# A change to a kernel

A Trainium2 kernel in raw Bass. Each change is traced through the code before it is run; then its result is given, and at the end why.

## The inputs

From the reference program:

~~~python
kernel_name = 'mk_gnn_ffn_d1_gnn_r64_172ed7'
~~~

The reference program's inputs, by name, type and shape:

~~~text
x: float32 [128, 768]
src: int32 [4096]
dst: int32 [4096]
L0_gnn_W1: float32 [768, 6144]
L0_gnn_a_src1: float32 [8, 768]
L0_gnn_a_dst1: float32 [8, 768]
L0_gnn_b1: float32 [6144]
L0_gnn_W2: float32 [6144, 768]
L0_gnn_a_src2: float32 [1, 768]
L0_gnn_a_dst2: float32 [1, 768]
L0_gnn_b2: float32 [768]
L0_ffn_Wg: float32 [768, 8]
L0_ffn_bg: float32 [8]
L0_ffn_W1: float32 [8, 768, 3072]
L0_ffn_b1: float32 [8, 3072]
L0_ffn_W2: float32 [8, 3072, 768]
L0_ffn_b2: float32 [8, 768]
L0_ffn_Wv: float32 [768]
L0_ffn_bv: float32 []
L0_ffn_Wm: float32 [768]
L0_ffn_bm: float32 []
L0_ffn_Wo: float32 [2, 768]
L0_ffn_bo: float32 [768]
L0_ffn_bk_scale: float32 []
~~~

## The kernel

This version passes the check below. Parts that the changes do not touch are left out, as marked.

~~~python
import concourse.bass as bass
from concourse import mybir
from contextlib import ExitStack
P = 128
N = 128
D = 768
HEADS = 8
EDGES = 4096
EXPERTS = 8
HID = 3072
KT = D // P
HB = D // 2
QU = HID // D
CAP = 64
ROUNDS = EXPERTS
SLOTS = 8
GRAINS = 4
KEEP = 12
EPS = 1e-5
VMAX = 3.0
FCLAMP = 10.0
NEG = -1e30
FAR = 1e18
GROUP = 4
GNN_HALVES = 2 * 2 * HEADS
ROUND_HALVES = 2 * 2 * QU
UNITS = [("up", 0), ("up", 1), ("down", 0), ("up", 2), ("down", 1), ("up", 3), ("down", 2), ("down", 3)]
def gnn_moe_kernel(nc, x, src, dst, gw1, gas1, gad1, gb1, gw2, gas2, gad2, gb2,
                   wg, bg, w1, b1, w2, b2, wv, bv, wm, bm, wo, bo, bks, out):
    f32, f32r, bf16, i32 = mybir.dt.float32, mybir.dt.float32r, mybir.dt.bfloat16, mybir.dt.int32
    ALU, ACT = mybir.AluOpType, mybir.ActivationFunctionType
    AX = mybir.AxisListType.X
    V, S, G, T = nc.vector, nc.scalar, nc.gpsimd, nc.tensor
    ctx = ExitStack()
    with ctx:
        ctx.enter_context(nc.allow_non_contiguous_dma(reason="the gate's columns, 768 words each"))
        def sem(name):
            return ctx.enter_context(nc.semaphore(name))
        base = (nc.sbuf_base + 31) // 32 * 32
        ctx.enter_context(nc.sbuf_tensor("slab", [P, (nc.sbuf_usable_end - base - 64) // 4], f32))
        top = [base]
        def size(shape, dt):
            n = 2 if dt == bf16 else 4
            for s in shape[1:]:
                n *= s
            return (n + 31) // 32 * 32
        def place(name, shape, dt=f32):
            t = nc.alloc_sbuf_tensor_at(name, shape, dt, offset=top[0])
            top[0] += size(shape, dt)
            return t
        def region(tenants):
            first, end, got = top[0], top[0], []
            for tensors in tenants:
                top[0] = first
                got += [place(*t) for t in tensors]
                end = max(end, top[0])
            top[0] = end
            return got
        raw = place("raw", [P, SLOTS, 3, D])
        h_sb, whi, wlo = region([
            [("h_sb", [P, HEADS, D])],
            [("whi", [P, GRAINS, 3, HB], f32r), ("wlo", [P, GRAINS, 3, HB], f32r)]])
        (src_hot, dst_hot, eluT, gathered, upper, biased, active, hidden,
         y_sb, ffn, place_now, place_T) = region([
             [("src_hot", [P, 8, P], bf16), ("dst_hot", [P, 8, P], bf16)],
             [("eluT", [P, HEADS * KT, P])],
             [("gathered", [P, KT, P], f32r), ("upper", [P, 2, D]), ("biased", [P, KT, CAP]),
              ("active", [P, KT, CAP]), ("hidden", [P, 2, KT, P], f32r), ("y_sb", [P, D]),
              ("ffn", [P, D]), ("place_now", [P, P]), ("place_T", [P, P])]])
        rows, cf_d, cf_u, cf_t, v_row, alt, alt_i, g_rows = region([
            [("rows", [1, 2, D])],
            [("cf_d", [1, N, 4]), ("cf_u", [1, N + 1, 4]), ("cf_t", [1, 16]), ("v_row", [1, P]),
             ("alt", [1, 2, P]), ("alt_i", [1, P], i32), ("g_rows", [1, 6, P])]])
        att_rows, wo_rows, wv_rows = region([
            [("att_rows", [P, 2, 2, D])],
            [("wo_rows", [P, 2, D]), ("wv_rows", [P, D])]])
        att2_rows = place("att2_rows", [P, 2, D])
        bias_rows = place("bias_rows", [P, 2, D])
        x_sb = place("x_sb", [P, D])
        x1 = place("x1", [P, D])
        xc = place("xc", [P, D])
        xn = place("xn", [P, D])
# ... lines 83 to 91 left out
        free_i = place("free_i", [P, P], i32)
        part_i = place("part_i", [P, 1], i32)
        free_f = place("free_f", [P, P])
        part_f = place("part_f", [P, 1])
        ident = place("ident", [P, P])
# ... lines 97 to 100 left out
        ones = place("ones", [P, P])
# ... lines 102 to 112 left out
        bk_c = place("bk_c", [P, 1])
# ... lines 114 to 122 left out
        best8 = place("best8", [P, EXPERTS])
        rank = place("rank", [P, EXPERTS + 2])
        over = place("over", [P, EXPERTS])
        route_f = place("route_f", [P, 2])
        route = place("route", [P, 2], i32)
        score_row = place("score_row", [1, 2, P])
        top16 = place("top16", [1, 16])
        keep = place("keep", [P, 1])
        feats = place("feats", [P, 2])
        assert top[0] <= nc.sbuf_usable_end, (top[0], nc.sbuf_usable_end)
        ps = ctx.enter_context(nc.psum_tensor("ps", [P, 8, 512], f32))
        def col(i, n=1):
            return small[:, i:i + n]
        SUM, MEAN, VAR, RSTD, MX, SS, RS = 0, 1, 2, 3, 4, 12, 20
        TOPP, NEGZ, SCORE, THR, VCOL, SMAX, IDX = 28, 29, 30, 31, 32, 33, 34
        raw_in = [sem(f"raw_in{i}") for i in range(SLOTS)]
        used = sem("used")
        x_in, edges_in, small_in = sem("x_in"), sem("edges_in"), sem("small_in")
        row_in = sem("row_in")
        spread = sem("spread")
        iota_done, pool_ones = sem("iota_done"), sem("pool_ones")
        dve_step = sem("dve_step")
# ... lines 145 to 159 left out
                                                          sem("thr_ready"), sem("thr_done"))
        hi_ready, lo_ready, lo_pool = sem("hi_ready"), sem("lo_ready"), sem("lo_pool")
        upper_ready = sem("upper_ready")
        turned, biased_ready, gelu_done, hidden_ready = (sem("turned"), sem("biased_ready"),
                                                         sem("gelu_done"), sem("hidden_ready"))
        y_ready, scattered, ffn_added = sem("y_ready"), sem("scattered"), sem("ffn_added")
        place_ready, place_turned, place_T_ready = (sem("place_ready"), sem("place_turned"),
                                                    sem("place_T_ready"))
        gather_done, gathered_ready = sem("gather_done"), sem("gathered_ready")
        v_ready, v_turned, g_ready, g_turned = sem("v_ready"), sem("v_turned"), sem("g_ready"), sem("g_turned")
        cf_step = sem("cf_step")
        final_ready, out_done = sem("final_ready"), sem("out_done")
        def used_in(r, pos):
            return GRAINS * (2 * HEADS + 2 * QU * r + pos)
        def blocks(t):
            return t.rearrange("p (b c) -> p b c", b=2)
        block = ctx.enter_context(nc.Block())
        @block.sync
        def _(sp):
            def gnn_half(n):
                unit, half = n // 2, n % 2
                if unit < HEADS:
                    rows_ = gw1[half * 3 * P:(half + 1) * 3 * P, unit * D:(unit + 1) * D]
                else:
                    at = (unit - HEADS) * D + half * 3 * P
                    rows_ = gw2[at:at + 3 * P, :]
                return rows_.rearrange("(k p) c -> p k c", p=P)
# ... lines 187 to 213 left out
        def _(pool):
# ... lines 215 to 217 left out
            def fetch(i):
                for j in range(2):
                    pool.dma_start(rows[0:1, j, :], pairs[i][j]).then_inc(row_in, 16)
            G.iota(free_i[:, :], pattern=[[1, P]], base=0, channel_multiplier=0).then_inc(iota_done, 1)
            G.iota(part_i[:, :], pattern=[[0, 1]], base=0, channel_multiplier=1).then_inc(iota_done, 1)
            G.memset(half_pow[:, :], -0.5).then_inc(pool_ones, 1)
            fetch(0)
            pool.wait_ge(var_ready, 1)
            pool.wait_ge(pool_ones, 1)
            G.tensor_tensor(col(RSTD), col(VAR), half_pow[:, :], ALU.pow).then_inc(rstd_ready, 1)
            for i in range(len(pairs)):
                pool.wait_ge(row_in, 32 * (i + 1))
                if 2 <= i < HEADS:
                    pool.wait_ge(alpha_used, i - 1)
                if i < HEADS:
                    target = att_rows[:, i % 2, :, :]
                    n = 2
                else:
                    target = targets[i - HEADS]
                    if target is wo_rows:
                        pool.wait_ge(alpha_used, HEADS)
                    n = 1 if i == len(pairs) - 1 else 2
                    target = target[:, :].unsqueeze(1) if n == 1 else target[:, :, :]
                G.partition_broadcast(target.rearrange("p a c -> p (a c)"),
                                      rows[0:1, 0:n, :].rearrange("p a c -> p (a c)")).then_inc(spread, 1)
                if i + 1 < len(pairs):
                    pool.wait_ge(spread, i + 1)
                    fetch(i + 1)
            pool.wait_ge(var_ready, 2)
            G.tensor_tensor(col(RSTD), col(VAR), half_pow[:, :], ALU.pow).then_inc(rstd_ready, 1)
            def round_(r):
                for pos in range(2 * QU):
                    slot = (2 * pos + 1) % SLOTS
                    pool.wait_ge(hi_ready, GRAINS * (2 * QU * r + pos) + 4)
                    G.tensor_tensor(wlo[:, 3, :, :], raw[:, slot, :, HB:D], whi[:, 3, :, :].bitcast(f32),
                                    ALU.subtract).then_inc(lo_pool, 1)
            pool.wait_ge(route_ready, 1)
            rounds = pool.value_load(route[0:1, 0:1], min_val=ROUNDS, max_val=ROUNDS + 1)
            with pool.Fori(0, rounds) as r:
                round_(r)
        @block.scalar
        def _(act):
# ... lines 260 to 278 left out
            def take_head(h):
                act.wait_ge(used, GRAINS * (h + 1))
                b = 2 * (h % 2)
                S.copy(blocks(h_sb[:, h, :]), ps[:, b:b + 2, 0:HB]).then_inc(h_ready, 1)
            def exponents(a, n):
                act.wait_ge(att_shift, a + 1)
                S.activation(att_p[:, 0:n, :], att_e[:, 0:n, :], ACT.Exp).then_inc(att_exp, 1)
            def elu_exponent(k):
                act.wait_ge(elu_in, k + 1)
                S.activation(elu_e[:, k % 2, :, :], elu_e[:, k % 2, :, :], ACT.Exp).then_inc(elu_exp, 1)
# ... lines 289 to 299 left out
            for k in range(8, 16):
                elu_exponent(k)
            act.wait_ge(used, GRAINS * 2 * HEADS)
            S.copy(blocks(h2_sb[:, :]), ps[:, 0:2, 0:HB]).then_inc(h2_ready, 1)
            exponents(2, 1)
            act.wait_ge(gate_in, 1)
            S.activation(prob[:, :], prob[:, :], ACT.Exp)
            S.activation(col(SCORE), logit[:, EXPERTS:EXPERTS + 1], ACT.Exp, scale=-1.0).then_inc(gate_exp, 1)
            act.wait_ge(rank_done, 1)
            act.wait_ge(place_ready, 1)
            S.copy(hot_T[:, :], ps[0:EXPERTS, 7, 128:256]).then_inc(hot_T_ready, 1)
            def round_(r):
                def split_high(pos, grains):
                    for j in grains:
                        half, b = j // 2, j % 2
                        slot = (2 * pos + half) % SLOTS
                        if b == 0:
                            act.wait_ge(raw_in[slot], 16 * (GNN_HALVES // SLOTS + 2 * r + (2 * pos + half) // SLOTS + 1))
                        act.wait_ge(used, used_in(r, pos - 1) + j + 1)
                        S.copy(whi[:, j, :, :], raw[:, slot, :, b * HB:(b + 1) * HB]).then_inc(hi_ready, 1)
                def take_upper(q):
                    act.wait_ge(used, used_in(r, UNITS.index(("up", q)) + 1))
                    b = 2 * (q % 2)
                    S.copy(blocks(upper[:, q % 2, :]), ps[:, b:b + 2, 0:HB]).then_inc(upper_ready, 1)
                def gelu(q):
                    act.wait_ge(biased_ready, QU * r + q + 1)
                    S.activation(active[:, :, :], biased[:, :, :], ACT.Gelu_apprx_tanh).then_inc(gelu_done, 1)
                for pos, (kind, q) in enumerate(UNITS):
                    if kind == "up":
                        split_high(pos, range(GRAINS))
                        if q == 0:
                            act.wait_ge(place_turned, r + 1)
                            S.copy(place_T[:, :], ps[:, 5, HB:512]).then_inc(place_T_ready, 1)
                        if 1 <= q:
                            take_upper(q - 1)
                    else:
                        split_high(pos, range(2))
                        gelu(q)
                        split_high(pos, range(2, GRAINS))
                        if q == QU - 2:
                            take_upper(QU - 1)
                act.wait_ge(used, used_in(r, 2 * QU))
                S.copy(blocks(y_sb[:, :]), ps[:, 6:8, 0:HB]).then_inc(y_ready, 1)
            act.wait_ge(route_ready, 1)
            rounds = act.value_load(route[0:1, 0:1], min_val=ROUNDS, max_val=ROUNDS + 1)
            with act.Fori(0, rounds) as r:
                round_(r)
        @block.vector
        def _(dve):
            steps = [0]
            def step(ins):
                steps[0] += 1
                ins.then_inc(dve_step, 1)
                dve.wait_ge(dve_step, steps[0])
# ... lines 354 to 363 left out
            step(V.tensor_scalar(ident[:, :], free_f[:, :], part_f[:, :], None, ALU.is_equal))
            V.tensor_tensor(fold[:, :], ident[:, 0:CAP], ident[:, CAP:2 * CAP], ALU.add).then_inc(consts, 1)
            def normalise(source, i):
                step(V.tensor_scalar(col(MEAN), col(SUM), 1.0 / D, None, ALU.mult))
                step(V.tensor_scalar(xc[:, :], source[:, :], col(MEAN), None, ALU.subtract))
                step(V.tensor_tensor_reduce(out=xn[:, :], in0=xc[:, :], in1=xc[:, :], scale=1.0, scalar=0.0,
                                            op0=ALU.mult, op1=ALU.add, accum_out=col(SS)))
                V.tensor_scalar(col(VAR), col(SS), 1.0 / D, EPS, ALU.mult, ALU.add).then_inc(var_ready, 1)
                dve.wait_ge(rstd_ready, i)
                V.tensor_scalar(xn[:, :], xc[:, :], col(RSTD), None, ALU.mult).then_inc(xn_ready, 1)
            def take_xT(i):
                dve.wait_ge(xT_done, i)
                V.tensor_copy(xT[:, :, :].rearrange("p (b k) t -> p b (k t)", b=2),
                              ps[:, 5:7, 0:HB]).then_inc(xT_ready, 1)
# ... lines 378 to 394 left out
            def head_alpha(h):
                dve.wait_ge(h_ready, h + 1)
                dve.wait_ge(spread, h + 1)
                for j in range(2):
                    dot = V.tensor_tensor_reduce(out=xc[:, :], in0=h_sb[:, h, :], in1=att_rows[:, h % 2, j, :],
                                                 scale=1.0, scalar=0.0, op0=ALU.mult, op1=ALU.add,
                                                 accum_out=alpha[:, j, h:h + 1])
                    if j == 0:
                        step(dot)
                dot.then_inc(alpha_used, 1)
                dve.wait_ge(alpha_used, h + 1)
            def attention(a, n, dst_alpha, turned_at):
                R = ps[:, 4, 0:n * P].rearrange("p (h s) -> p h s", h=n)
# ... lines 408 to 413 left out
                step(V.reduce_max(col(MX, n), e, AX))
                V.tensor_tensor(e, e, col(MX, n).unsqueeze(2).to_broadcast(shape), ALU.subtract).then_inc(att_shift, 1)
                dve.wait_ge(att_exp, a + 1)
                step(V.tensor_tensor(p, p, counts[:, :].unsqueeze(1).to_broadcast(shape), ALU.mult))
                step(V.reduce_sum(col(SS, n), p, AX))
                step(V.reciprocal(col(RS, n), col(SS, n)))
                V.tensor_tensor(p, p, col(RS, n).unsqueeze(2).to_broadcast(shape), ALU.mult).then_inc(att_prob, 1)
                dve.wait_ge(att_turned, a + 1)
                V.tensor_copy(att_T[:, 0:n, :].rearrange("p h s -> p (h s)"), turned_at).then_inc(att_ready, 1)
            def elu(k):
# ... lines 424 to 428 left out
                step(V.tensor_tensor(y, ps[:, 5 + k % 2, 0:HB].rearrange("p (j t) -> p j t", j=3),
                                     gb1_T[:, 3 * k:3 * k + 3].unsqueeze(2).to_broadcast(shape), ALU.add))
                V.tensor_scalar(e, y, 0.0, None, ALU.min).then_inc(elu_in, 1)
                step(V.tensor_scalar(y, y, 0.0, None, ALU.max))
                if k % 8:
                    elu_out(k - 1)
            def elu_out(k):
                dve.wait_ge(elu_exp, k + 1)
                V.scalar_tensor_tensor(out=eluT[:, 3 * k:3 * k + 3, :], in0=elu_e[:, k % 2, :, :], scalar=-1.0,
                                       in1=elu_y[:, k % 2, :, :], op0=ALU.add, op1=ALU.add).then_inc(elu_ready, 1)
            for h in range(4):
                head_alpha(h)
            head_alpha(4)
            attention(0, GROUP, alpha[:, 1, 0:GROUP], ps[:, 4, 0:512])
            head_alpha(5)
            head_alpha(6)
            dve.wait_ge(bias_ready, 1)
            for k in range(4):
                elu(k)
            head_alpha(7)
            for k in range(4, 8):
                elu(k)
            elu_out(7)
            dve.wait_ge(spread, HEADS + 2)
            V.tensor_tensor(x1[:, :], x_sb[:, :], bias_rows[:, 0, :], ALU.add)
            attention(1, GROUP, alpha[:, 1, GROUP:2 * GROUP], ps[:, 4, 0:512])
# ... lines 455 to 457 left out
            dve.wait_ge(h2_ready, 1)
            dve.wait_ge(spread, HEADS + 1)
            for j in range(2):
                dot = V.tensor_tensor_reduce(out=xc[:, :], in0=h2_sb[:, :],
# ... lines 462 to 465 left out
            dot.then_inc(alpha_used, 1)
            dve.wait_ge(alpha_used, HEADS + 1)
            attention(2, 1, alpha2[:, 1, :], ps[:, 4, P:2 * P])
            dve.wait_ge(out2_done, 1)
# ... lines 470 to 475 left out
            step(V.reduce_max(col(SMAX), logit[:, 0:EXPERTS], AX))
            V.tensor_scalar(prob[:, :], logit[:, 0:EXPERTS], col(SMAX), None, ALU.subtract).then_inc(gate_in, 1)
            dve.wait_ge(gate_exp, 1)
            step(V.reduce_sum(col(SS), prob[:, :], AX))
# ... lines 480 to 484 left out
            step(V.tensor_reduce(col(IDX), best8[:, :], AX, ALU.min))
            V.tensor_scalar(hot[:, :], e8[:, :], col(IDX), None, ALU.is_equal).then_inc(onehot_ready, 1)
            dve.wait_ge(rank_done, 1)
            V.tensor_scalar(over[:, :], ps[:, 7, 24:32], float(CAP), None, ALU.is_gt)
# ... lines 489 to 491 left out
            V.tensor_scalar(place_now[:, :], slot_no[:, :, :].rearrange("p a j -> p (a j)"), rank[:, 0:1],
                            None, ALU.is_equal).then_inc(place_ready, 1)
            V.reduce_sum(route_f[:, 0:1], over[:, :], AX)
            step(V.tensor_tensor_reduce(out=best8[:, :], in0=over[:, :], in1=free_f[:, 0:EXPERTS], scale=1.0,
# ... lines 496 to 502 left out
            def take_gathered(r_done, bank):
                dve.wait_ge(gather_done, r_done)
                view = ps[:, bank, 0:HB].rearrange("p (k j) -> p k j", k=KT)
                V.tensor_copy(gathered[:, :, 0:CAP], view).then_inc(gathered_ready, 1)
                dve.wait_ge(gathered_ready, 2 * r_done - 1)
                V.tensor_tensor(gathered[:, :, CAP:P], view, gathered[:, :, 0:CAP].bitcast(f32),
                                ALU.subtract).then_inc(gathered_ready, 1)
            take_gathered(1, 6)
            step(V.tensor_tensor(b1_over[:, :, :], b1_T[:, 0:EXPERTS, :],
                                 over[:, :].unsqueeze(2).to_broadcast([P, EXPERTS, QU * KT]), ALU.mult))
            step(V.reduce_sum(b1_T[:, EXPERTS, :], b1_over[:, :, :].rearrange("p e j -> p j e"), AX))
            step(V.tensor_scalar(col(SCORE), col(SCORE), 1.0, None, ALU.add))
            V.reciprocal(col(SCORE), col(SCORE)).then_inc(score_ready, 1)
            dve.wait_ge(score_turned, 1)
            step(V.tensor_copy(score_row[:, 0, :], ps[0:1, 7, 256:384]))
            step(V.max(top16[:, 0:8], score_row[:, 0, :]))
            step(V.match_replace(out=score_row[:, 1, :], in_to_replace=top16[:, 0:8],
                                 in_values=score_row[:, 0, :], imm_value=-1.0))
            V.max(top16[:, 8:16], score_row[:, 1, :]).then_inc(thr_ready, 1)
            dve.wait_ge(thr_done, 1)
            V.tensor_scalar(keep[:, :], col(SCORE), ps[:, 7, 32:33], None, ALU.is_ge)
            dve.wait_ge(small_in, 16 * 10)
            V.scalar_tensor_tensor(out=x1[:, :], in0=bias_rows[:, 1, :], scalar=bk_c[:, :], in1=x1[:, :],
                                   op0=ALU.mult, op1=ALU.add)
            def add_ffn(n):
                dve.wait_ge(scattered, n)
                dve.wait_ge(ffn_added, n)
                V.tensor_tensor(blocks(ffn[:, :]), ps[:, 4:6, 0:HB], blocks(ffn[:, :]),
                                ALU.add).then_inc(ffn_added, 1)
            def round_(r):
                unit0 = 2 * QU * r
                def split_low(pos, grains):
                    for j in grains:
                        half, b = j // 2, j % 2
                        slot = (2 * pos + half) % SLOTS
                        dve.wait_ge(hi_ready, GRAINS * (unit0 + pos) + j + 1)
                        V.tensor_tensor(wlo[:, j, :, :], raw[:, slot, :, b * HB:(b + 1) * HB],
                                        whi[:, j, :, :].bitcast(f32), ALU.subtract).then_inc(lo_ready, 1)
                def add_bias(q):
                    dve.wait_ge(turned, QU * r + q + 1)
                    V.tensor_tensor(biased[:, :, :], ps[:, 4, 0:HB].rearrange("p (k j) -> p k j", k=KT),
                                    b1_T[:, bass.ds(r, 1), q * KT:(q + 1) * KT].rearrange("p o k -> p (o k)")
                                    .unsqueeze(2).to_broadcast([P, KT, CAP]),
                                    ALU.add).then_inc(biased_ready, 1)
                def split_hidden(q):
                    dve.wait_ge(gelu_done, QU * r + q + 1)
                    V.tensor_copy(hidden[:, q % 2, :, 0:CAP], active[:, :, :]).then_inc(hidden_ready, 1)
                    dve.wait_ge(hidden_ready, 2 * (QU * r + q) + 1)
                    V.tensor_tensor(hidden[:, q % 2, :, CAP:P], active[:, :, :],
                                    hidden[:, q % 2, :, 0:CAP].bitcast(f32), ALU.subtract).then_inc(hidden_ready, 1)
                for pos, (kind, q) in enumerate(UNITS):
                    if kind == "up":
                        split_low(pos, range(3))
                        if q == 0:
                            add_ffn(r + 1)
                            dve.wait_ge(place_turned, r + 1)
                            V.tensor_scalar(place_now[:, :], slot_no[:, :, :].rearrange("p a j -> p (a j)"),
                                            rank[:, bass.ds(r + 1, 1)], None, ALU.is_equal).then_inc(place_ready, 1)
                    else:
                        split_low(pos, range(1))
                        add_bias(q)
                        split_low(pos, range(1, 2))
                        split_hidden(q)
                        split_low(pos, range(2, 3))
                        if q == QU - 2:
                            take_gathered(r + 2, 5)
            dve.wait_ge(route_ready, 1)
            rounds = dve.value_load(route[0:1, 0:1], min_val=ROUNDS, max_val=ROUNDS + 1)
            with dve.Fori(0, rounds) as r:
                round_(r)
            dve.wait_ge(scattered, rounds + 1)
            dve.wait_ge(ffn_added, rounds + 1)
            step(V.tensor_tensor(blocks(ffn[:, :]), ps[:, 4:6, 0:HB], blocks(ffn[:, :]), ALU.add))
            dve.wait_ge(spread, HEADS + 4)
            step(V.tensor_scalar(ffn[:, :], ffn[:, :], col(TOPP), None, ALU.mult))
            step(V.tensor_tensor_reduce(out=xc[:, :], in0=ffn[:, :], in1=wv_rows[:, :], scale=1.0, scalar=0.0,
                                        op0=ALU.mult, op1=ALU.add, accum_out=col(VCOL)))
            step(V.tensor_tensor(col(VCOL), col(VCOL), bv_c[:, :], ALU.add))
            V.tensor_scalar(col(VCOL), col(VCOL), VMAX, -VMAX, ALU.min, ALU.max).then_inc(v_ready, 1)
            V.tensor_tensor(x1[:, :], x1[:, :], ffn[:, :], ALU.add)
            V.tensor_scalar(alt_i[:, :], free_i[0:1, :], 1, None, ALU.bitwise_and)
            V.memset(cf_d[:, :, :], 1.0)
            step(V.memset(cf_u[:, 0, :], 0.0))
            V.memset(cf_u[:, 0, 0:1], FAR)
            step(V.memset(cf_u[:, 0, 2:3], FAR))
            step(V.tensor_copy(alt[:, 0, :], alt_i[:, :]))
            step(V.tensor_scalar(alt[:, 1, :], alt[:, 0, :], -2.0, 1.0, ALU.mult, ALU.add))
            dve.wait_ge(v_turned, 1)
            step(V.tensor_copy(v_row[:, :], ps[0:1, 7, 0:P]))
            V.tensor_tensor(cf_d[:, :, 0], v_row[:, :], alt[:, 1, :], ALU.mult)
            step(V.tensor_tensor(cf_d[:, :, 2], v_row[:, ::-1], alt[:, 1, :], ALU.mult))
            CF_UNROLL, CF_OPS = 4, 5
            with dve.Fori(0, N // CF_UNROLL) as i:
                for k in range(CF_UNROLL):
                    at = i * CF_UNROLL + k
                    u = cf_u[:, bass.ds(at, 1), :].rearrange("p o (d c) -> p (o d) c", d=2)
                    nxt = cf_u[:, bass.ds(at + 1, 1), :].rearrange("p o (d c) -> p (o d) c", d=2)
                    dd = cf_d[:, bass.ds(at, 1), :].rearrange("p o (d c) -> p (o d) c", d=2)
                    sq = cf_t[:, 0:4].rearrange("p (d c) -> p d c", d=2)
                    ops = [
                        lambda: V.tensor_tensor(sq, u, u, ALU.mult),
                        lambda: V.tensor_tensor(cf_t[:, 4:6], sq[:, :, 0], sq[:, :, 1], ALU.add),
                        lambda: V.reciprocal(cf_t[:, 6:8], cf_t[:, 4:6]),
                        lambda: V.tensor_tensor(cf_t[:, 8:12].rearrange("p (d c) -> p d c", d=2), u,
                                                cf_t[:, 6:8].unsqueeze(2).to_broadcast([1, 2, 2]), ALU.mult),
                        lambda: V.tensor_tensor(nxt, cf_t[:, 8:12].rearrange("p (d c) -> p d c", d=2), dd, ALU.add),
                    ]
                    for o, op in enumerate(ops):
                        op().then_inc(cf_step, 1)
                        dve.wait_ge(cf_step, i * (CF_UNROLL * CF_OPS) + k * CF_OPS + o + 1)
            g = [g_rows[:, n, :] for n in range(6)]
            step(V.tensor_tensor(g[0], cf_u[:, 1:N + 1, 0], cf_d[:, :, 0], ALU.subtract))
            step(V.tensor_tensor(g[0], g[0], alt[:, 1, :], ALU.mult))
            step(V.tensor_tensor(g[1], cf_u[:, N:0:-1, 2], alt[:, 1, ::-1], ALU.mult))
            step(V.tensor_tensor(g[0], g[0], g[1], ALU.add))
            step(V.tensor_tensor(g[1], cf_u[:, 1:N + 1, 1], cf_u[:, N:0:-1, 3], ALU.add))
            step(V.tensor_scalar(g[1], g[1], -1.0, None, ALU.add))
            V.tensor_tensor(g[2], g[0], g[0], ALU.mult)
            step(V.tensor_tensor(g[3], g[1], g[1], ALU.mult))
            step(V.tensor_tensor(g[2], g[2], g[3], ALU.add))
            step(V.reciprocal(g[3], g[2]))
            V.tensor_tensor(g[4], g[0], g[3], ALU.mult)
            V.tensor_tensor(g[5], g[1], g[3], ALU.mult).then_inc(g_ready, 1)
            dve.wait_ge(g_turned, 1)
            step(V.tensor_scalar(feats[:, :], ps[:, 7, 40:42], keep[:, :], FCLAMP, ALU.mult, ALU.min))
            step(V.tensor_scalar(feats[:, :], feats[:, :], -FCLAMP, bk_c[:, :], ALU.max, ALU.mult))
            step(V.scalar_tensor_tensor(out=x1[:, :], in0=wo_rows[:, 0, :], scalar=feats[:, 0:1], in1=x1[:, :],
                                        op0=ALU.mult, op1=ALU.add))
            V.scalar_tensor_tensor(out=xc[:, :], in0=wo_rows[:, 1, :], scalar=feats[:, 1:2], in1=x1[:, :],
                                   op0=ALU.mult, op1=ALU.add).then_inc(final_ready, 1)
        @block.tensor
        def _(pe):
            def turn_x(i):
                pe.wait_ge(xn_ready, i)
                for k in range(KT):
                    last = T.transpose(ps[:, 5 + k // 3, (k % 3) * P:(k % 3 + 1) * P], xn[:, k * P:(k + 1) * P],
                                       ident[:, :])
                last.then_inc(xT_done, 1)
            pe.wait_ge(consts, 1)
# ... lines 642 to 656 left out
            def raw_ready(n):
                pe.wait_ge(raw_in[n % SLOTS], 16 * (n // SLOTS + 1))
# ... lines 659 to 670 left out
            def scores(a, n, source):
                if a:
                    pe.wait_ge(att_ready, a)
                for h in range(n):
                    last = T.matmul(ps[:, 4, h * P:(h + 1) * P], source(h).to_broadcast([P, P]), ident[:, :],
                                    start=True, stop=True)
                last.then_inc(att_scores, 1)
            def turn_weights(a, n, first):
                pe.wait_ge(att_prob, a + 1)
                for h in range(n):
                    last = T.transpose(ps[:, 4, first + h * P:first + (h + 1) * P], att_p[:, h, :], ident[:, :])
                last.then_inc(att_turned, 1)
# ... lines 683 to 715 left out
            for k in range(4, 8):
                aggregate(k)
            pe.wait_ge(h_ready, HEADS - 1)
            head_down(0)
            pe.wait_ge(alpha_used, HEADS)
            scores(1, GROUP, lambda h: alpha[:, 0, GROUP + h:GROUP + h + 1])
            head_down(1)
# ... lines 723 to 729 left out
            for h in range(4, HEADS):
                head_down(h)
            pe.wait_ge(alpha_used, HEADS + 1)
            scores(2, 1, lambda h: alpha2[:, 0, :])
            turn_weights(2, 1, P)
# ... lines 735 to 748 left out
            T.matmul(ps[:, 7, 24:32], ones[:, :], hot[:, :], start=True, stop=True)
            T.transpose(ps[0:EXPERTS, 7, 128:256], hot[:, :], ident[:, :]).then_inc(rank_done, 1)
            def gather(bank):
                for k in range(KT):
                    last = T.matmul(ps[:, bank, k * CAP:(k + 1) * CAP], xn[:, k * P:(k + 1) * P],
                                    place_now[:, 0:CAP], start=True, stop=True)
                last.then_inc(gather_done, 1)
# ... lines 756 to 762 left out
            pe.wait_ge(score_ready, 1)
            T.matmul(ps[0:1, 7, 256:384], col(SCORE), ident[:, :], start=True, stop=True).then_inc(score_turned, 1)
            pe.wait_ge(thr_ready, 1)
            T.matmul(ps[:, 7, 32:33], ones[0:1, :], top16[0:1, KEEP - 1:KEEP], start=True,
                     stop=True).then_inc(thr_done, 1)
            def round_(r):
                unit0 = 2 * QU * r
                def stream(pos, stationary, bank, first, last_):
                    for j in range(GRAINS):
                        half, b = j // 2, j % 2
                        if j < 3:
                            pe.wait_ge(lo_ready, 3 * (unit0 + pos) + j + 1)
                        else:
                            pe.wait_ge(lo_pool, unit0 + pos + 1)
                        for k in range(3):
                            for part in (whi, wlo):
                                last = T.matmul(ps[:, bank + b, 0:HB], stationary[:, 3 * half + k, :],
                                                part[:, j, k, :],
                                                start=(first and half == 0 and k == 0 and part is whi),
                                                stop=(last_ and half == 1 and k == 2 and part is wlo))
                        last.then_inc(used, 1)
                for pos, (kind, q) in enumerate(UNITS):
                    if kind == "up":
                        if q == 0:
                            pe.wait_ge(gathered_ready, 2 * r + 2)
                        stream(pos, gathered, 2 * (q % 2), True, True)
                        if q == 0:
                            pe.wait_ge(ffn_added, r + 2)
                            T.transpose(ps[:, 5, HB:512], place_now[:, :], ident[:, :]).then_inc(place_turned, 1)
                        if q == QU - 1:
                            pe.wait_ge(place_ready, r + 2)
                            pe.wait_ge(place_T_ready, r + 1)
                            gather(5)
                    else:
                        pe.wait_ge(upper_ready, QU * r + q + 1)
                        for k in range(KT):
                            last = T.matmul(ps[:, 4, k * CAP:(k + 1) * CAP], upper[:, q % 2, k * P:(k + 1) * P],
                                            fold[:, :], start=True, stop=True)
                        last.then_inc(turned, 1)
                        pe.wait_ge(hidden_ready, 2 * (QU * r + q + 1))
                        stream(pos, hidden[:, q % 2, :, :], 6, q == 0, q == QU - 1)
                pe.wait_ge(y_ready, r + 1)
                pe.wait_ge(gathered_ready, 2 * r + 4)
                for b in range(2):
                    last = T.matmul(ps[:, 4 + b, 0:HB], place_T[:, :], y_sb[:, b * HB:(b + 1) * HB],
                                    start=True, stop=True)
                last.then_inc(scattered, 1)
            pe.wait_ge(route_ready, 1)
            rounds = pe.value_load(route[0:1, 0:1], min_val=ROUNDS, max_val=ROUNDS + 1)
            with pe.Fori(0, rounds) as r:
                round_(r)
            pe.wait_ge(v_ready, 1)
            T.matmul(ps[0:1, 7, 0:P], col(VCOL), ident[:, :], start=True, stop=True).then_inc(v_turned, 1)
            pe.wait_ge(g_ready, 1)
            for n in range(2):
                last = T.matmul(ps[:, 7, 40 + n:41 + n], g_rows[0:1, 4 + n, :], ones[0:1, 0:1],
                                start=True, stop=True)
            last.then_inc(g_turned, 1)
_SHAPES = {
    "x": (N, D), "src": (EDGES,), "dst": (EDGES,), "L0_gnn_W1": (D, HEADS * D), "L0_gnn_a_src1": (HEADS, D),
    "L0_gnn_a_dst1": (HEADS, D), "L0_gnn_b1": (HEADS * D,), "L0_gnn_W2": (HEADS * D, D),
    "L0_gnn_a_src2": (1, D), "L0_gnn_a_dst2": (1, D), "L0_gnn_b2": (1, D), "L0_ffn_Wg": (D, EXPERTS),
    "L0_ffn_bg": (1, EXPERTS), "L0_ffn_W1": (EXPERTS, D, HID), "L0_ffn_b1": (EXPERTS, HID),
    "L0_ffn_W2": (EXPERTS, HID, D), "L0_ffn_b2": (EXPERTS, D), "L0_ffn_Wv": (1, D), "L0_ffn_bv": (1, 1),
    "L0_ffn_Wm": (D, 1), "L0_ffn_bm": (1, 1), "L0_ffn_Wo": (2, D), "L0_ffn_bo": (1, D),
    "L0_ffn_bk_scale": (1, 1),
}
def kernel(**inputs):
# ... lines 831 to 836 left out
    for name, shape in _SHAPES.items():
        a = _np.ascontiguousarray(inputs[name]).reshape(shape)
        arrays[f"in_{name}"] = a
        args.append(nc.dram_tensor(f"in_{name}", shape, _mybir.dt.from_np(a.dtype), kind="ExternalInput").ap())
    out = nc.dram_tensor("out", (N, D), _mybir.dt.float32, kind="ExternalOutput").ap()
# ... lines 842 to 845 left out
~~~

## The check

Each version is built for the chip and then run in the instruction-level simulator with its race detector on. The run must end, and the outputs must be finite and agree with the reference within bounds. A version can fail by a data race, a semaphore race, a deadlock, NaN or inf, wrong values, a read of memory that it has not written, or a refusal by the build. The simulator fills memory that was never written with NaN and refuses most reads of bytes that still belong to an earlier tile.

## Change 1, to the kernel above

~~~diff
--- before.py
+++ after.py
@@ -21,6 +21,11 @@
 FCLAMP = 10.0
 NEG = -1e30
 FAR = 1e18
+CL = 8
+CH = N // CL
+BACK = 32
+CP = BACK + CH
+CHUNK_SCALE = 2.3 ** -CL
 GROUP = 4
 GNN_HALVES = 2 * 2 * HEADS
 ROUND_HALVES = 2 * 2 * QU
@@ -67,10 +72,15 @@
              [("gathered", [P, KT, P], f32r), ("upper", [P, 2, D]), ("biased", [P, KT, CAP]),
               ("active", [P, KT, CAP]), ("hidden", [P, 2, KT, P], f32r), ("y_sb", [P, D]),
               ("ffn", [P, D]), ("place_now", [P, P]), ("place_T", [P, P])]])
-        rows, cf_d, cf_u, cf_t, v_row, alt, alt_i, g_rows = region([
-            [("rows", [1, 2, D])],
-            [("cf_d", [1, N, 4]), ("cf_u", [1, N + 1, 4]), ("cf_t", [1, 16]), ("v_row", [1, P]),
-             ("alt", [1, 2, P]), ("alt_i", [1, P], i32), ("g_rows", [1, 6, P])]])
+        (rows, cf_w, cf_v, cf_t, cf_m, cf_mm, cf_s, cf_x, cf_n, cf_p, cf_b, cf_y, cf_th, cf_q, cf_r, cf_a,
+         cf_d, cf_c, cf_g, cf_e, cf_f) = region([
+             [("rows", [1, 2, D])],
+             [("cf_w", [CP, CL + 2, 4 * (CL + 2)]), ("cf_v", [CP, CL]), ("cf_t", [CP, 4 * (CL + 2)]),
+              ("cf_m", [CP, CH, 16]), ("cf_mm", [2, CH, 16]), ("cf_s", [2, CH, 4]), ("cf_x", [2, 4, 4]),
+              ("cf_n", [2, CH]), ("cf_p", [CP, CH, 4]), ("cf_b", [CP, 4]), ("cf_y", [CP, CL + 1, 2, 4]),
+              ("cf_th", [CP, CL + 1, 2]), ("cf_q", [CP, 3, CL, 2]), ("cf_r", [CP, CL]), ("cf_a", [CP, CL, 2]),
+              ("cf_d", [CH, CL, 2]), ("cf_c", [CH, CL, 2]), ("cf_g", [CH, CL, 2]), ("cf_e", [CH, CL]),
+              ("cf_f", [P, CL, 2])]])
         att_rows, wo_rows, wv_rows = region([
             [("att_rows", [P, 2, 2, D])],
             [("wo_rows", [P, 2, D]), ("wv_rows", [P, D])]])
@@ -129,6 +139,20 @@
         top16 = place("top16", [1, 16])
         keep = place("keep", [P, 1])
         feats = place("feats", [P, 2])
+        shifted_i = place("shifted_i", [P, 4], i32)
+        shifted = place("shifted", [P, 4])
+        wide_i = place("wide_i", [P, 2, P], i32)
+        wide = place("wide", [P, 2, P])
+        to_forward = place("to_forward", [P, CP])
+        to_back = place("to_back", [P, CP])
+        step_mask = place("step_mask", [P, CL])
+        own_step = place("own_step", [P, CL])
+        v_steps = place("v_steps", [P, CL])
+        own_chunk = place("own_chunk", [CP, CH])
+        direction = place("direction", [CP, 2])
+        to_chunks = place("to_chunks", [2, CP])
+        turn_back = place("turn_back", [CP, CH])
+        to_nodes = place("to_nodes", [CH, P])
         assert top[0] <= nc.sbuf_usable_end, (top[0], nc.sbuf_usable_end)
         ps = ctx.enter_context(nc.psum_tensor("ps", [P, 8, 512], f32))
         def col(i, n=1):
@@ -166,8 +190,8 @@
         place_ready, place_turned, place_T_ready = (sem("place_ready"), sem("place_turned"),
                                                     sem("place_T_ready"))
         gather_done, gathered_ready = sem("gather_done"), sem("gathered_ready")
-        v_ready, v_turned, g_ready, g_turned = sem("v_ready"), sem("v_turned"), sem("g_ready"), sem("g_turned")
-        cf_step = sem("cf_step")
+        v_ready, v_turned = sem("v_ready"), sem("v_turned")
+        cf_init, cf_ready, cf_moved = sem("cf_init"), sem("cf_ready"), sem("cf_moved")
         final_ready, out_done = sem("final_ready"), sem("out_done")
         def used_in(r, pos):
             return GRAINS * (2 * HEADS + 2 * QU * r + pos)
@@ -245,6 +269,17 @@
                     fetch(i + 1)
             pool.wait_ge(var_ready, 2)
             G.tensor_tensor(col(RSTD), col(VAR), half_pow[:, :], ALU.pow).then_inc(rstd_ready, 1)
+            pool.wait_ge(spread, len(pairs))
+            G.memset(cf_w[:, 0:2, :], 0.0).then_inc(cf_init, 1)
+            G.memset(cf_s[:, 0, :], 0.0).then_inc(cf_init, 1)
+            G.memset(cf_d[:, :, 1], -1.0)
+            pool.wait_ge(cf_init, 2)
+            for at in range(2):
+                for row, sign in ((0, 1.0), (1, 1.0), (2, -1.0), (3, -1.0)):
+                    first = 4 * row + 2 * at + row % 2
+                    G.memset(cf_w[:, at, first::16], sign)
+            G.memset(cf_s[:, 0, 0:1], 1.0 / FAR)
+            G.memset(cf_s[:, 0, 2:3], 1.0).then_inc(cf_init, 1)
             def round_(r):
                 for pos in range(2 * QU):
                     slot = (2 * pos + 1) % SLOTS
@@ -340,6 +375,7 @@
                             take_upper(QU - 1)
                 act.wait_ge(used, used_in(r, 2 * QU))
                 S.copy(blocks(y_sb[:, :]), ps[:, 6:8, 0:HB]).then_inc(y_ready, 1)
+            S.preload_act_table(ACT.Gelu_apprx_tanh)
             act.wait_ge(route_ready, 1)
             rounds = act.value_load(route[0:1, 0:1], min_val=ROUNDS, max_val=ROUNDS + 1)
             with act.Fori(0, rounds) as r:
@@ -436,6 +472,27 @@
                 dve.wait_ge(elu_exp, k + 1)
                 V.scalar_tensor_tensor(out=eluT[:, 3 * k:3 * k + 3, :], in0=elu_e[:, k % 2, :, :], scalar=-1.0,
                                        in1=elu_y[:, k % 2, :, :], op0=ALU.add, op1=ALU.add).then_inc(elu_ready, 1)
+            V.tensor_scalar(shifted_i[:, 0:1], part_i[:, :], 3, None, ALU.logical_shift_right)
+            V.tensor_scalar(shifted_i[:, 1:2], part_i[:, :], CL - 1, None, ALU.bitwise_and)
+            V.tensor_scalar(shifted_i[:, 2:3], part_i[:, :], CH - 1, None, ALU.bitwise_and)
+            V.tensor_scalar(wide_i[:, 0, :], free_i[:, :], 3, None, ALU.logical_shift_right)
+            V.tensor_scalar(wide_i[:, 1, :], free_i[:, :], 5, None, ALU.logical_shift_right)
+            V.memset(to_forward[:, :], 0.0)
+            step(V.memset(to_back[:, :], 0.0))
+            V.tensor_copy(wide[:, :, :], wide_i[:, :, :])
+            step(V.tensor_copy(shifted[:, 0:3], shifted_i[:, 0:3]))
+            step(V.tensor_scalar(shifted[:, 3:4], shifted[:, 0:1], -1.0, float(CH - 1), ALU.mult, ALU.add))
+            V.tensor_scalar(to_forward[:, 0:CH], free_f[:, 0:CH], shifted[:, 0:1], None, ALU.is_equal)
+            V.tensor_scalar(to_back[:, BACK:CP], free_f[:, 0:CH], shifted[:, 3:4], None, ALU.is_equal)
+            V.tensor_scalar(step_mask[:, :], free_f[:, 0:CL], shifted[:, 1:2], None, ALU.is_equal)
+            V.tensor_scalar(own_chunk[:, :], free_f[0:CP, 0:CH], shifted[0:CP, 2:3], CHUNK_SCALE,
+                            ALU.is_equal, ALU.mult)
+            V.tensor_scalar(direction[:, 0:1], part_f[0:CP, :], float(CH), None, ALU.is_lt)
+            V.tensor_scalar(direction[:, 1:2], part_f[0:CP, :], float(BACK), None, ALU.is_ge)
+            V.tensor_scalar(to_chunks[:, :], wide[0:2, 1, 0:CP], part_f[0:2, :], None, ALU.is_equal)
+            V.tensor_scalar(turn_back[BACK:CP, :], free_f[BACK:CP, 0:CH], part_f[BACK:CP, :], None, ALU.add)
+            step(V.tensor_scalar(to_nodes[:, :], wide[0:CH, 0, :], part_f[0:CH, :], None, ALU.is_equal))
+            V.tensor_scalar(turn_back[BACK:CP, :], turn_back[BACK:CP, :], float(CP - 1), None, ALU.is_equal)
             for h in range(4):
                 head_alpha(h)
             head_alpha(4)
@@ -520,7 +577,10 @@
                                  in_values=score_row[:, 0, :], imm_value=-1.0))
             V.max(top16[:, 8:16], score_row[:, 1, :]).then_inc(thr_ready, 1)
             dve.wait_ge(thr_done, 1)
-            V.tensor_scalar(keep[:, :], col(SCORE), ps[:, 7, 32:33], None, ALU.is_ge)
+            step(V.tensor_scalar(keep[:, :], col(SCORE), ps[:, 7, 32:33], None, ALU.is_ge))
+            V.tensor_scalar(own_step[:, :], step_mask[:, :], keep[:, :], None, ALU.mult)
+            dve.wait_ge(spread, HEADS + 3)
+            V.tensor_scalar(wo_rows[:, 1, :], wo_rows[:, 1, :], -1.0, None, ALU.mult)
             dve.wait_ge(small_in, 16 * 10)
             V.scalar_tensor_tensor(out=x1[:, :], in0=bias_rows[:, 1, :], scalar=bk_c[:, :], in1=x1[:, :],
                                    op0=ALU.mult, op1=ALU.add)
@@ -578,54 +638,63 @@
             step(V.tensor_tensor_reduce(out=xc[:, :], in0=ffn[:, :], in1=wv_rows[:, :], scale=1.0, scalar=0.0,
                                         op0=ALU.mult, op1=ALU.add, accum_out=col(VCOL)))
             step(V.tensor_tensor(col(VCOL), col(VCOL), bv_c[:, :], ALU.add))
-            V.tensor_scalar(col(VCOL), col(VCOL), VMAX, -VMAX, ALU.min, ALU.max).then_inc(v_ready, 1)
+            step(V.tensor_scalar(col(VCOL), col(VCOL), VMAX, -VMAX, ALU.min, ALU.max))
+            V.tensor_scalar(v_steps[:, :], step_mask[:, :], col(VCOL), None, ALU.mult).then_inc(v_ready, 1)
             V.tensor_tensor(x1[:, :], x1[:, :], ffn[:, :], ALU.add)
-            V.tensor_scalar(alt_i[:, :], free_i[0:1, :], 1, None, ALU.bitwise_and)
-            V.memset(cf_d[:, :, :], 1.0)
-            step(V.memset(cf_u[:, 0, :], 0.0))
-            V.memset(cf_u[:, 0, 0:1], FAR)
-            step(V.memset(cf_u[:, 0, 2:3], FAR))
-            step(V.tensor_copy(alt[:, 0, :], alt_i[:, :]))
-            step(V.tensor_scalar(alt[:, 1, :], alt[:, 0, :], -2.0, 1.0, ALU.mult, ALU.add))
+            dve.wait_ge(cf_init, 3)
             dve.wait_ge(v_turned, 1)
-            step(V.tensor_copy(v_row[:, :], ps[0:1, 7, 0:P]))
-            V.tensor_tensor(cf_d[:, :, 0], v_row[:, :], alt[:, 1, :], ALU.mult)
-            step(V.tensor_tensor(cf_d[:, :, 2], v_row[:, ::-1], alt[:, 1, :], ALU.mult))
-            CF_UNROLL, CF_OPS = 4, 5
-            with dve.Fori(0, N // CF_UNROLL) as i:
-                for k in range(CF_UNROLL):
-                    at = i * CF_UNROLL + k
-                    u = cf_u[:, bass.ds(at, 1), :].rearrange("p o (d c) -> p (o d) c", d=2)
-                    nxt = cf_u[:, bass.ds(at + 1, 1), :].rearrange("p o (d c) -> p (o d) c", d=2)
-                    dd = cf_d[:, bass.ds(at, 1), :].rearrange("p o (d c) -> p (o d) c", d=2)
-                    sq = cf_t[:, 0:4].rearrange("p (d c) -> p d c", d=2)
-                    ops = [
-                        lambda: V.tensor_tensor(sq, u, u, ALU.mult),
-                        lambda: V.tensor_tensor(cf_t[:, 4:6], sq[:, :, 0], sq[:, :, 1], ALU.add),
-                        lambda: V.reciprocal(cf_t[:, 6:8], cf_t[:, 4:6]),
-                        lambda: V.tensor_tensor(cf_t[:, 8:12].rearrange("p (d c) -> p d c", d=2), u,
-                                                cf_t[:, 6:8].unsqueeze(2).to_broadcast([1, 2, 2]), ALU.mult),
-                        lambda: V.tensor_tensor(nxt, cf_t[:, 8:12].rearrange("p (d c) -> p d c", d=2), dd, ALU.add),
-                    ]
-                    for o, op in enumerate(ops):
-                        op().then_inc(cf_step, 1)
-                        dve.wait_ge(cf_step, i * (CF_UNROLL * CF_OPS) + k * CF_OPS + o + 1)
-            g = [g_rows[:, n, :] for n in range(6)]
-            step(V.tensor_tensor(g[0], cf_u[:, 1:N + 1, 0], cf_d[:, :, 0], ALU.subtract))
-            step(V.tensor_tensor(g[0], g[0], alt[:, 1, :], ALU.mult))
-            step(V.tensor_tensor(g[1], cf_u[:, N:0:-1, 2], alt[:, 1, ::-1], ALU.mult))
-            step(V.tensor_tensor(g[0], g[0], g[1], ALU.add))
-            step(V.tensor_tensor(g[1], cf_u[:, 1:N + 1, 1], cf_u[:, N:0:-1, 3], ALU.add))
-            step(V.tensor_scalar(g[1], g[1], -1.0, None, ALU.add))
-            V.tensor_tensor(g[2], g[0], g[0], ALU.mult)
-            step(V.tensor_tensor(g[3], g[1], g[1], ALU.mult))
-            step(V.tensor_tensor(g[2], g[2], g[3], ALU.add))
-            step(V.reciprocal(g[3], g[2]))
-            V.tensor_tensor(g[4], g[0], g[3], ALU.mult)
-            V.tensor_tensor(g[5], g[1], g[3], ALU.mult).then_inc(g_ready, 1)
-            dve.wait_ge(g_turned, 1)
-            step(V.tensor_scalar(feats[:, :], ps[:, 7, 40:42], keep[:, :], FCLAMP, ALU.mult, ALU.min))
-            step(V.tensor_scalar(feats[:, :], feats[:, :], -FCLAMP, bk_c[:, :], ALU.max, ALU.mult))
+            step(V.tensor_copy(cf_v[:, :], ps[0:CP, 7, 0:CL]))
+            V.tensor_copy(cf_d[:, :, 0], cf_v[0:CH, :])
+            for i in range(CL):
+                n = 4 * (CL + 1 - i)
+                step(V.tensor_tensor(cf_t[:, 0:n], cf_w[:, i + 1, 4:4 + n], cf_w[:, i, 0:n], ALU.subtract))
+                step(V.scalar_tensor_tensor(out=cf_w[:, i + 2, 0:n], in0=cf_w[:, i + 1, 0:n],
+                                            scalar=cf_v[:, i:i + 1], in1=cf_t[:, 0:n], op0=ALU.mult, op1=ALU.add))
+            V.tensor_tensor(cf_m[:, :, :].rearrange("p c (a b) -> p c a b", a=2),
+                            cf_w[:, CL:CL + 2, 0:8].unsqueeze(1).to_broadcast([CP, CH, 2, 8]),
+                            own_chunk[:, :].unsqueeze(2).unsqueeze(3).to_broadcast([CP, CH, 2, 8]),
+                            ALU.mult).then_inc(cf_ready, 1)
+            dve.wait_ge(cf_moved, 1)
+            step(V.tensor_copy(cf_mm[:, :, :], ps[0:2, 7, 0:16 * CH].rearrange("p (c m) -> p c m", c=CH)))
+            for c in range(CH - 1):
+                step(V.tensor_tensor(cf_x[:, :, :], cf_mm[:, c, :].rearrange("p (a b) -> p a b", a=4),
+                                     cf_s[:, c, :].unsqueeze(1).to_broadcast([2, 4, 4]), ALU.mult))
+                step(V.reduce_sum(cf_s[:, c + 1, :], cf_x[:, :, :], AX))
+            step(V.tensor_reduce(cf_n[:, :], cf_s[:, :, :], AX, ALU.max, apply_absolute_value=True))
+            step(V.reciprocal(cf_n[:, :], cf_n[:, :]))
+            V.tensor_tensor(cf_s[:, :, :], cf_s[:, :, :], cf_n[:, :].unsqueeze(2).to_broadcast([2, CH, 4]),
+                            ALU.mult).then_inc(cf_ready, 1)
+            dve.wait_ge(cf_moved, 2)
+            step(V.tensor_tensor(cf_p[:, :, :], ps[0:CP, 7, 0:4 * CH].rearrange("p (c m) -> p c m", c=CH),
+                                 own_chunk[:, :].unsqueeze(2).to_broadcast([CP, CH, 4]), ALU.mult))
+            step(V.reduce_sum(cf_b[:, :], cf_p[:, :, :].rearrange("p c m -> p m c"), AX))
+            step(V.tensor_tensor(cf_y[:, :, :, :], cf_w[:, 1:CL + 2, 0:8].rearrange("p s (a b) -> p s a b", a=2),
+                                 cf_b[:, :].unsqueeze(1).unsqueeze(1).to_broadcast([CP, CL + 1, 2, 4]), ALU.mult))
+            step(V.reduce_sum(cf_th[:, :, :], cf_y[:, :, :, :], AX))
+            tx, ty = cf_th[:, 1:CL + 1, :], cf_th[:, 0:CL, :]
+            V.tensor_tensor(cf_q[:, 0, :, :], ty, ty, ALU.mult)
+            V.tensor_tensor(cf_q[:, 1, :, :], tx, ty, ALU.mult)
+            step(V.tensor_tensor(cf_q[:, 2, :, :], tx[:, :, ::-1], ty, ALU.mult))
+            V.reduce_sum(cf_r[:, :], cf_q[:, 0, :, :], AX)
+            V.reduce_sum(cf_a[:, :, 0], cf_q[:, 1, :, :], AX)
+            step(V.tensor_tensor(cf_a[:, :, 1], cf_q[:, 2, :, 0], cf_q[:, 2, :, 1], ALU.subtract))
+            step(V.reciprocal(cf_r[:, :], cf_r[:, :]))
+            V.tensor_tensor(cf_a[:, :, :], cf_a[:, :, :], cf_r[:, :].unsqueeze(2).to_broadcast([CP, CL, 2]),
+                            ALU.mult).then_inc(cf_ready, 1)
+            dve.wait_ge(cf_moved, 3)
+            step(V.tensor_tensor(cf_c[:, :, :], ps[0:CH, 7, 0:2 * CL].rearrange("p (j c) -> p j c", j=CL),
+                                 cf_d[:, :, :], ALU.subtract))
+            step(V.tensor_tensor(cf_g[:, :, :], cf_c[:, :, :], cf_c[:, :, :], ALU.mult))
+            step(V.reduce_sum(cf_e[:, :], cf_g[:, :, :], AX))
+            step(V.reciprocal(cf_e[:, :], cf_e[:, :]))
+            V.tensor_tensor(cf_g[:, :, :], cf_c[:, :, :], cf_e[:, :].unsqueeze(2).to_broadcast([CH, CL, 2]),
+                            ALU.mult).then_inc(cf_ready, 1)
+            dve.wait_ge(cf_moved, 4)
+            step(V.tensor_tensor(cf_f[:, :, :], ps[:, 7, 0:2 * CL].rearrange("p (j c) -> p j c", j=CL),
+                                 own_step[:, :].unsqueeze(2).to_broadcast([P, CL, 2]), ALU.mult))
+            step(V.reduce_sum(feats[:, :], cf_f[:, :, :].rearrange("p j c -> p c j"), AX))
+            step(V.tensor_scalar(feats[:, :], feats[:, :], FCLAMP, -FCLAMP, ALU.min, ALU.max))
+            step(V.tensor_scalar(feats[:, :], feats[:, :], bk_c[:, :], None, ALU.mult))
             step(V.scalar_tensor_tensor(out=x1[:, :], in0=wo_rows[:, 0, :], scalar=feats[:, 0:1], in1=x1[:, :],
                                         op0=ALU.mult, op1=ALU.add))
             V.scalar_tensor_tensor(out=xc[:, :], in0=wo_rows[:, 1, :], scalar=feats[:, 1:2], in1=x1[:, :],
@@ -812,12 +881,22 @@
             with pe.Fori(0, rounds) as r:
                 round_(r)
             pe.wait_ge(v_ready, 1)
-            T.matmul(ps[0:1, 7, 0:P], col(VCOL), ident[:, :], start=True, stop=True).then_inc(v_turned, 1)
-            pe.wait_ge(g_ready, 1)
-            for n in range(2):
-                last = T.matmul(ps[:, 7, 40 + n:41 + n], g_rows[0:1, 4 + n, :], ones[0:1, 0:1],
-                                start=True, stop=True)
-            last.then_inc(g_turned, 1)
+            T.matmul(ps[0:CP, 7, 0:CL], to_forward[:, :], v_steps[:, :], start=True, stop=False)
+            T.matmul(ps[0:CP, 7, 0:CL], to_back[:, :], v_steps[:, ::-1], start=False, stop=True).then_inc(v_turned, 1)
+            pe.wait_ge(cf_ready, 1)
+            T.matmul(ps[0:2, 7, 0:16 * CH], direction[:, :], cf_m[:, :, :].rearrange("p c m -> p (c m)"),
+                     start=True, stop=True).then_inc(cf_moved, 1)
+            pe.wait_ge(cf_ready, 2)
+            T.matmul(ps[0:CP, 7, 0:4 * CH], to_chunks[:, :], cf_s[:, :, :].rearrange("p c m -> p (c m)"),
+                     start=True, stop=True).then_inc(cf_moved, 1)
+            pe.wait_ge(cf_ready, 3)
+            T.matmul(ps[0:CH, 7, 0:2 * CL], ident[0:CH, 0:CH], cf_a[0:CH, :, :].rearrange("p j c -> p (j c)"),
+                     start=True, stop=False)
+            T.matmul(ps[0:CH, 7, 0:2 * CL].rearrange("p (j c) -> p j c", j=CL), turn_back[BACK:CP, :],
+                     cf_a[BACK:CP, ::-1, :], start=False, stop=True).then_inc(cf_moved, 1)
+            pe.wait_ge(cf_ready, 4)
+            T.matmul(ps[:, 7, 0:2 * CL], to_nodes[:, :], cf_g[:, :, :].rearrange("p j c -> p (j c)"),
+                     start=True, stop=True).then_inc(cf_moved, 1)
 _SHAPES = {
     "x": (N, D), "src": (EDGES,), "dst": (EDGES,), "L0_gnn_W1": (D, HEADS * D), "L0_gnn_a_src1": (HEADS, D),
     "L0_gnn_a_dst1": (HEADS, D), "L0_gnn_b1": (HEADS * D,), "L0_gnn_W2": (HEADS * D, D),
~~~

### Trace

1. Diff in order.
- Constants CL=8, CH=16, BACK=32, CP=48, CHUNK_SCALE=2.3^-8.
- The `rows` region gets 20 new `cf_*` tenants; fourteen masks and index tensors are placed at the end.
- `g_ready`, `g_turned` and `cf_step` go; `cf_init`, `cf_ready` and `cf_moved` come.
- Pool: memsets of `cf_w`, `cf_s`, `cf_d` before its rounds.
- Scalar: a Gelu table preload.
- Vector: mask building before `head_alpha(0)`; `own_step`; negated `wo_rows[:, 1, :]`; a chunked recurrence replacing the 128-step loop.
- PE: v, chunk, state, fold and node matmuls, all in bank 7.

2. Space. New tenants: 1600+32+160+1024+1024+256+64+64+256+32+288+96+192+32+64+64+64+64+32+64 = 5472 B, below `rows` at 6144. The old tenants took 9312, so the region shrinks by 3168. Added tensors: 32+32+1024+1024+192+192+32+32+32+64+32+192+64+512 = 3456. Net growth is 288 B; hidden placements prevent a total.

3. May Pool overwrite `rows` too early? `pool.wait_ge(spread, len(pairs))` follows the last broadcast, and every fetch was waited through `row_in`. Both zero memsets are waited by `cf_init` 2 before the sign memsets overwrite them. `cf_d[:, :, 1]` has no increment. The Trainium skill's GPSIMD page says each core walks its instructions in turn and completion needs all eight, so the last memset's increment covers the earlier ones. Vector waits for 3.

4. Mask order on Vector. `shifted_i`, `wide_i` and both zero memsets precede the step on `to_back`; `shifted[:, 0:3]` is stepped, then `shifted[:, 3:4]`, then the comparisons. `turn_back` is written, a step on `to_nodes` follows, then the in-place compare. Each source is written first. Integer shifts use int32 and the copies convert to f32.

5. `cf_w` coverage. Signs: at=0 puts e0 at 0, e1 at 5, -e0 at 8, -e1 at 13, repeating by 16; at=1 uses 2, 7, 10, 15. Moving four words multiplies by -i. Trip i=0: n=36 reads `[1, 4:40]`, `[0, 0:36]`, writes `[2, 0:36]`. i=4: n=20 reads `[5, 4:24]`, and row 5 was written to 24 at i=3. i=7: n=8 reads `[8, 4:12]`, written to 12 at i=6, and writes `[9, 0:8]`. No unwritten word is read, and each operation is stepped.

6. Does the algebra match? The old form is u/|u|² + (v·alt, 1). With re z = alt·re u and im z = -im u it becomes z = v - i - 1/z, which the shifted recurrence gives as a ratio of successive terms. Rows 8 and 9 form the next state, a 4x4 map of 16 numbers. The final imaginary part has the opposite sign; `cf_d[:, :, 1] = -1` supplies +1 and the negated `wo_rows` row supplies the sign.

7. Chunk routing. Node chunk s goes forward to partition s, and back to 32+15-s with `v_steps[:, ::-1]`. `turn_back` is one where part+free=47: partition 32 to column 15, 39 to 8, 47 to 0; `cf_a[BACK:CP, ::-1, :]` restores step order. `to_chunks` sends chain 0 to partitions 0..31 and chain 1 to 32..47. `to_nodes` gives node n chunk n>>3, and `own_step` keeps n&7 times `keep`. Values agree.

8. Can a reciprocal meet zero? Partitions 16..31 have v=0 but receive chain 0 states. Im z starts near -1 and each trip gives Im z ≤ -1, as -1/z keeps that sign. So |z| ≥ 1 and no term vanishes, in the idle partitions too. Growth per eight steps lies roughly between 47 and 18000, times 1/783; over 15 chunks that is about 1e-19 to 1e21, inside fp32. `cf_n` normalises the state before `cf_th`, so squares stay near 1e-6 or above. The second `own_chunk` factor cancels in the ratio.

9. `wo_rows` timing. Spreads after the eight heads bring att2, bias, wo and wv. HEADS+3 is the `wo_rows` broadcast and precedes the in-place negation; many steps precede its use. Pool reaches that broadcast with `alpha_used` at HEADS, already passed by Vector. No cycle.

10. Bank 7 handoffs. PE waits `v_ready`, writes, Vector copies after `v_turned`; `cf_ready` 1 comes after that stepped copy, and `cf_moved` 1 admits Vector. Counts 2, 3, 4 repeat this: the `cf_mm` copy, the `cf_p` read and the `cf_c` read are all stepped before the next `cf_ready`. Column range 0:256 overlaps the old hot transpose at 128:256 and score data. Those were consumed before the rounds; ScalarE's last y read is waited by PE through `y_ready`. `used` is unaffected.

11. Engine operands. `cf_m` uses three free dimensions (16, 2, 8), with zero steps in inputs only. `cf_y` is 9, 2, 4. The largest matmul output is 256 columns. Starts are 0 or 32, and paired SBUF inputs start in one quadrant. The v matmuls both span K=128 and share a zero region with start only on the first.

12. Third handoff: the first matmul uses `ident[0:CH, 0:CH]` on rows 0..15, the second `turn_back[BACK:CP, :]` on rows 32..47, both into `ps[0:CH, 7, 0:16]` with no semaphore between. Can they collide? The Trainium skill's PSUM page says writes from different row tiles to one bank and quadrant can. Its TensorE page says matmuls start and complete in program order, so the accumulation order holds; but that does not rule out overlap. This remains a hazard on the chip. Whether the race detector looks at two writes of one in-order engine is not shown.

13. Scalar preload: it precedes the rounds, after the hot copy; it touches no buffer. The later Gelu needs that set in any case.

14. Weighing: values, ranges, coverage and semaphore counts close. The riskiest new access is the row-32 accumulation of step 12, closed as to order by PE's program order only; a bank conflict is the remaining possible failure. The forecast is a pass, with that reservation.

Verdict before the run: it passes the check (chance of passing: 71 in 100).

### Result

The version failed with a data race.

~~~text
PsumBankConflict: PSUM bank conflict (core 0): PE WRITE(ps) and the earlier PE WRITE(ps) both use PSUM bank 7, partitions 0-31, and nothing orders them: the earlier instruction is PE instruction #2132 and engine PE is only synchronized with PE instructions through #2131. PSUM collision: two Tensor Engine matmuls from different row tiles (stationary operands at SBUF partitions 0 and 32, tiling mode 32x32) write the same PSUM bank quadrant (partitions 0-15 and 0-15) without ordering. The PE array runs different row tiles of one tiling mode concurrently; on trn2 this is NRT error 1004 (PSUM_COLLISION) at 4 or more fp32 columns per matmul and silently wrong sums at 1-2 columns.
Prior Instruction I-2638 :  PE Matmult wait:S[cf_ready]>=3 out=[dt.float32@ps_set+3584:[[4096, 16], [1, 16]]] in=[dt.float32@cf_a_80_set:[[16, 16], [1, 16]], dt.float32@ident_108_set:[[128, 16], [1, 16]]] start_tensor_calc=True stop_tensor_calc=False tile_size=(32, 32) tile_position=(0, 0) 
Current Instruction I-2639 :  PE Matmult out=[dt.float32@ps_set+3584:[[4096, 16], [1, 16]]] in=[dt.float32@cf_a_80_set+526:[[16, 16], [-2, 8], [1, 2]], dt.float32@turn_back_156_set+512:[[16, 16], [1, 16]]] start_tensor_calc=False stop_tensor_calc=True tile_size=(32, 32) tile_position=(32, 0)  update:S[cf_moved]++1
~~~

## Trying a fix

Step 12 found this: I-2638 reads rows 0-15 (`ident`), I-2639 rows 32-47 (`turn_back`); both write bank 7, partitions 0-15. PE is synchronized only through #2131, one short of #2132. PE must wait on the first matmul's completion; a separate semaphore leaves `cf_moved` at 3.

~~~diff
--- before.py
+++ after.py
@@ -193,4 +193,5 @@
         v_ready, v_turned = sem("v_ready"), sem("v_turned")
         cf_init, cf_ready, cf_moved = sem("cf_init"), sem("cf_ready"), sem("cf_moved")
+        cf_half = sem("cf_half")
         final_ready, out_done = sem("final_ready"), sem("out_done")
         def used_in(r, pos):
@@ -892,5 +893,6 @@
             pe.wait_ge(cf_ready, 3)
             T.matmul(ps[0:CH, 7, 0:2 * CL], ident[0:CH, 0:CH], cf_a[0:CH, :, :].rearrange("p j c -> p (j c)"),
-                     start=True, stop=False)
+                     start=True, stop=False).then_inc(cf_half, 1)
+            pe.wait_ge(cf_half, 1)
             T.matmul(ps[0:CH, 7, 0:2 * CL].rearrange("p (j c) -> p j c", j=CL), turn_back[BACK:CP, :],
                      cf_a[BACK:CP, ::-1, :], start=False, stop=True).then_inc(cf_moved, 1)
~~~

The increment sits on the first matmul itself, so the row-32 matmul starts only after that write has landed; `cf_half` reaches 1 once and `cf_moved` keeps its counts. The `v_steps` pair uses all 128 rows, and the other bank 7 handoffs already wait through Vector. One more semaphore is needed, against three removed and three added by the change. The remaining risk is a value fault in the folded result or the last handoff, which the race hid. Chance of passing: 87 in 100.

The patched version passed the check.

The pass confirms that a completion wait between the two matmuls orders their writes, and that the race hid no second fault this check catches; the patched version was not run on a chip. It cures the fault and keeps the chunked recurrence. It gives up any overlap of the row-32 matmul with the first, and takes one more semaphore. No other printed handoff of the change needs the same wait.

## Why change 1 failed

The Trainium skill's PSUM page decides: software must order TensorE writes from different row tiles into one bank and quadrant. Before the change, the final pair read `g_rows[0:1, 4 + n, :]` and `ones[0:1, 0:1]`, both at partition 0, so it stayed in one row tile.

A chip would be harmed: that page measured error 1004 at four or more fp32 columns, and here there are 16. This kernel on a chip was not run.

The trace in hindsight. Step 12 found the exact pair and the rule, then left it as a "hazard on the chip" because whether the detector looks at two writes of one in-order engine "is not shown". Step 14 called it "closed as to order by PE's program order only", named a bank conflict as the remaining possible failure and still forecast a pass. Program order does not protect the bank, and the page cited in step 12 already said so. The operands were printed, so the forecast had what it needed to be a failure.

Step 3 holds. Each core takes its instructions in turn, and an instruction completes only when all eight cores have signalled, idle ones included. The third `cf_init` increment, on the last `cf_s` memset, therefore follows the `cf_d` memset and the sign memsets of `cf_w`.

Step 2's totals are right. Step 10 has a harmless slip: the score row lies at columns 256:384, outside 0:256. Besides the hot transpose, the new range overlaps the counts at 24:32 and the threshold at 32.

To carry over. When matmuls read operand slices at different start partitions and write one PSUM bank and quadrant, accumulating or not, work out each row tile from start and row count; if they differ within one tiling mode, PE program order does not order the writes.
